# A change to a kernel

A Trainium2 kernel in raw Bass. Each change is traced through the code before it is run; then its result is given, and at the end why.

## The inputs

From the reference program:

~~~python
kernel_name = 'mk_gnn_resnorm_d4_gnn_r8_d339b7'
~~~

The reference program's inputs, by name, type and shape:

~~~text
x: float32 [6250, 128]
src: int32 [106250]
dst: int32 [106250]
edge_type_4: int32 [106250]
edge_weight1: float32 [106250, 1]
node_type_3: int32 [6250]
L0_gnn_W: float32 [128, 128]
L0_gnn_W_self: float32 [128, 128]
L0_gnn_a_in: float32 [4, 64]
L0_gnn_a_out: float32 [4, 64]
L0_gnn_bias: float32 [128]
L0_gnn_ln_gamma: float32 [128]
L0_gnn_ln_beta: float32 [128]
L1_gnn_W_in: float32 [3, 128, 128]
L1_gnn_b_in: float32 [3, 128]
L1_gnn_Wk: float32 [2, 3, 128, 128]
L1_gnn_bk: float32 [2, 3, 128]
L1_gnn_Wq: float32 [2, 3, 128, 128]
L1_gnn_bq: float32 [2, 3, 128]
L1_gnn_Wv: float32 [2, 3, 128, 128]
L1_gnn_bv: float32 [2, 3, 128]
L1_gnn_Wa: float32 [2, 3, 128, 128]
L1_gnn_ba: float32 [2, 3, 128]
L1_gnn_a_rel: float32 [2, 4, 4, 32, 32]
L1_gnn_m_rel: float32 [2, 4, 4, 32, 32]
L1_gnn_mu: float32 [2, 4, 4]
L1_gnn_skip: float32 [2, 3]
L2_gnn_W: float32 [128, 128]
L2_gnn_b: float32 [128]
L3_gnn_edge_w: float32 [1, 128]
L3_gnn_edge_b: float32 [128]
L3_gnn_w1: float32 [128, 128]
L3_gnn_b1: float32 [128]
L3_gnn_w2: float32 [128, 128]
L3_gnn_b2: float32 [128]
L3_gnn_res_w: float32 [128, 128]
L3_gnn_res_b: float32 [128]
L3_gnn_eps: float32 [1]
L3_gnn_gamma: float32 [128]
L3_gnn_beta: float32 [128]
~~~

## The kernel

This version passes the check below. Parts that the changes do not touch are left out, as marked.

~~~python
from contextlib import ExitStack
import concourse.bass as bass
from concourse import mybir
P = 128
N = 6250
E = 106250
D = 128
H = 4
HD = D // H
R = 4
T = 3
NB = -(-N // P)
NP = NB * P
EC = -(-E // (P * 16)) * 16
NT = 880
assert (P * EC + NB * (P - 1)) // P <= NT and P * EC >= E
NTP = 896
TB = NTP // 32
CH = 8
NI = NT // CH // 2
EI = EC // CH // 2
BIG = 1.0e30
RW = 4
# ... lines 24 to 31 left out
ds = bass.ds
class Space:
# ... lines 34 to 38 left out
    def __exit__(self, *a):
        self.ctx.__exit__(*a)
        if a[0] is None:
            self.nc.clear_and_free_semaphores(self.sems)
            self.nc.all_engine_barrier()
    def sb(self, name, shape, dt=F32):
        return self.ctx.enter_context(self.nc.sbuf_tensor(f"{self.tag}_{name}", shape, dt))
    def ps(self, name, shape, dt=F32):
        return self.ctx.enter_context(self.nc.psum_tensor(f"{self.tag}_{name}", shape, dt))
    def sem(self, name):
        self.sems.append(self.nc.alloc_semaphore(f"{self.tag}_{name}"))
        return self.sems[-1]
# ... lines 51 to 54 left out
        self.pool, self.sem = pool, sem
    def __call__(self):
        self.pool.sem_inc(self.sem, 1)
class Chain:
    def __init__(self, eng, sem):
        self.eng, self.sem, self.n = eng, sem, 0
    def __call__(self, ins):
        self.n += 1
        ins.then_inc(self.sem, 1)
        self.eng.wait_ge(self.sem, self.n)
def pairs(eng, count, chunk):
    for b in (0, 1):
        chunk(b, 0, b, True)
    with eng.Fori(1, count) as i:
        for b in (0, 1):
            chunk(i * 2 + b, i, b, False)
def tiles(eng, count, tile):
    for b in (0, 1):
        tile(b, 0, b, True)
    with eng.Fori(1, count // 2) as i:
        for b in (0, 1):
# ... lines 76 to 81 stand in the diff
    return v.tensor_scalar(out, in_, 1.0, None, ALU.mult)
def cols3(ap):
    return ap.rearrange("p (a b) -> p a b", b=1)
def load_inputs(nc, g, a):
    with Space(nc, "ld") as s:
        loaded, made, chain, cast = s.sem("loaded"), s.sem("made"), s.sem("chain"), s.sem("cast")
# ... lines 88 to 94 left out
        def _(sp):
# ... lines 96 to 103 left out
            sp.dma_start(g.EW[0:full, :], w[0:full * EC].rearrange("(p c) -> p c", c=EC)).then_inc(loaded, 16)
            sp.dma_start(g.EW[full:full + 1, 0:E - full * EC],
# ... lines 106 to 112 left out
        def _(pool):
            pool.memset(g.ident[:, :], 0.0).then_inc(made, 1)
            pool.iota(g.iota[:, :], pattern=[[1, P]], base=0, channel_multiplier=0,
# ... lines 116 to 123 left out
        def _(v):
# ... lines 125 to 127 left out
            v.memset(g.EW[:, :], 0.0)
# ... lines 129 to 133 left out
            v.tensor_copy(g.iota_b[:, :], g.iota[:, :])
            v.tensor_copy(g.ident_b[:, :], g.ident[:, :])
            v.wait_ge(loaded, 12 * 16)
            for k in (0, 1):
                v.tensor_copy(g.NODE[:, k, :], keys[:, k, :])
                v.tensor_scalar(lo[:, :], keys[:, k, :], P - 1, None, ALU.bitwise_and)
                link(v.tensor_scalar(hi[:, :], keys[:, k, :], 7, None, ALU.arith_shift_right))
                v.tensor_copy(g.DIG[:, k, :, 0], lo[:, :])
                link(v.tensor_copy(g.DIG[:, k, :, 1], hi[:, :]))
# ... lines 143 to 145 left out
def count_keys(nc, g, k, tag):
    with Space(nc, tag) as s:
        staged, hot, counted = s.sem("staged"), s.sem("hot"), s.sem("counted")
        chain, summed, made = s.sem("chain"), s.sem("summed"), s.sem("made")
        dig = s.sb("dig", [P, 2, CH, 2])
# ... lines 151 to 155 left out
        end = s.sb("end", [P, NB])
        diag = s.sb("diag", [NB, NB])
        endc = s.sb("endc", [NB, 1])
        first = s.sb("first", [NB, NT])
        full = s.sb("full", [NB, NT])
        pc = s.ps("pc", [P, 512])
        pt = s.ps("pt", [P, 512])
# ... lines 163 to 171 left out
        def _(v):
            v.memset(zero[:, :], 0.0).then_inc(hot, 1)
            def chunk(c, i, b, first):
                move(v, dig[:, b, :, :], g.DIG[:, k, ds(c * CH, CH), :]).then_inc(staged, 1)
                v.wait_ge(staged, c + 1)
                if not first:
                    v.wait_ge(counted, c - 1)
                for j in range(CH):
                    v.tensor_scalar(olo[:, b, j, :], g.iota_b[:, :], dig[:, b, j, 0:1], None, ALU.is_equal)
                    last = v.tensor_scalar(ohi[:, b, j, :], g.iota_b[:, 0:NB], dig[:, b, j, 1:2], None, ALU.is_equal)
                last.then_inc(hot, 1)
            pairs(v, EI, chunk)
            link = Chain(v, chain)
            v.wait_ge(counted, 2 * EI + 1)
            link(v.tensor_copy(g.CNT[:, k, :], pc[:, 0:NB]))
            v.wait_ge(summed, 2)
# ... lines 188 to 197 left out
            v.tensor_scalar(full[:, :], first[:, :], endc[:, 0:1], None, ALU.is_ge).then_inc(summed, 1)
            v.wait_ge(summed, 5)
# ... lines 200 to 208 left out
        def _(pe):
            pe.wait_ge(hot, 1)
            pe.matmul(pc[:, 0:NB], zero[:, :], zero[:, 0:NB], start=True, stop=False, skip_group_check=True)
            def chunk(c, i, b, first):
                pe.wait_ge(hot, c + 2)
                for j in range(CH):
                    last = pe.matmul(pc[:, 0:NB], olo[:, b, j, :], ohi[:, b, j, :], start=False, stop=False,
                                     skip_group_check=True)
                last.then_inc(counted, 1)
            pairs(pe, EI, chunk)
# ... lines 219 to 221 left out
            pe.matmul(pt[:, 0:NB], g.ones[:, :], g.CNT[:, k, :], start=True, stop=True).then_inc(summed, 1)
            pe.matmul(pu[:, 0:NB], g.before[:, :], g.CNT[:, k, :], start=True, stop=True).then_inc(summed, 1)
            pe.wait_ge(summed, 3)
            for q in (0, 1):
                pe.matmul(pn[:, q, 0:HT], g.ones[0:NB, :], full[:, q * HT:(q + 1) * HT],
                          start=True, stop=True).then_inc(summed, 1)
def place_edges(nc, g, k, slots, tag):
    with Space(nc, tag) as s:
        staged, hot, turned, copied_b = s.sem("staged"), s.sem("hot"), s.sem("turned"), s.sem("copied_b")
        copied_f, equal, kept, tally = s.sem("copied_f"), s.sem("equal"), s.sem("kept"), s.sem("tally")
        tallied, carried, seen_ok, found = s.sem("tallied"), s.sem("carried"), s.sem("seen_ok"), s.sem("found")
        picked, ranked, index_ok, small = s.sem("picked"), s.sem("ranked"), s.sem("index_ok"), s.sem("small")
        sent = [s.sem(f"sent{q}") for q in range(4)]
        cleared, reset_ok, zeroed = s.sem("cleared"), s.sem("reset_ok"), s.sem("zeroed")
        dig = s.sb("dig", [P, 2, CH, 2])
        rec = s.sb("rec", [P, 2, CH, RW])
# ... lines 238 to 242 left out
        before = s.sb("before", [P, CH, P])
# ... lines 244 to 251 left out
        pt = s.ps("pt", [P, 1, CH, P], BF16)
        pe_q = s.ps("pe_q", [P, CH, P])
        pd = s.ps("pd", [P, 2, 512])
        pr = s.ps("pr", [P, 2, 512])
# ... lines 256 to 263 left out
        @block.vector
        def _(v):
            v.memset(zrow[:, :], 0.0).then_inc(zeroed, 1)
            v.memset(reset[:, :, :], 1.0).then_inc(reset_ok, 1)
            v.wait_ge(reset_ok, 1)
            v.memset(reset[:, :, 0:1], 0.0)
# ... lines 270 to 293 stand in the diff
                v.tensor_copy(seq[:, b, :, 1:CH + 1],
                              pd[:, b, 0:CH * NB].rearrange("p (j h) -> p h j", j=CH)).then_inc(carried, 1)
                v.wait_ge(carried, c + 1)
                v.tensor_tensor_scan(seen[:, b, :, :].rearrange("p h j -> p (h j)"),
# ... lines 298 to 344 stand in the diff
                              start=True, stop=False)
# ... lines 346 to 352 stand in the diff
                act.wait_ge(turned, c + 1)
                if not first:
                    act.wait_ge(found, c - 1)
                act.activation(otb[:, b, :, :], pt[:, 0, :, :], ACT.Copy).then_inc(copied_b, 1)
                act.activation(otf[:, b, :, :], pt[:, 0, :, :], ACT.Copy).then_inc(copied_f, 1)
            pairs(act, EI, chunk)
        @block.gpsimd
        def _(pool):
            pool.wait_ge(cleared, 64)
            passed = Passed(pool, waited)
            def chunk(c, i, b, first):
                pool.wait_ge(index_ok, c + 1)
                for j in range(CH):
                    q = j % 4
                    pool.wait_ge(sent[q], (c * 2 + j // 4) * 16)
                    passed()
                    pool.indirect_dma_start(
                        out=slots[q], out_offset=bass.IndirectOffsetOnAxis(ap=idx[:, b, j:j + 1], axis=0),
                        in_=rec[:, b, j, :], in_offset=None).then_inc(sent[q], 16)
            pairs(pool, EI, chunk)
            for q in range(4):
                pool.wait_ge(sent[q], EC // 4 * 16)
def slot_tables(nc, g, k, slots, flags, tag):
    with Space(nc, tag) as s:
        loaded, chain, turned, back, out = s.sem("loaded"), s.sem("chain"), s.sem("turned"), s.sem("back"), s.sem("out")
        copied = s.sem("copied")
# ... lines 379 to 381 left out
        pt = s.ps("pt", [P, 2, 512])
# ... lines 383 to 394 left out
        def _(v):
# ... lines 396 to 411 left out
            link(v.tensor_copy(local4[:, :].rearrange("p (t h) -> p t h", h=H),
                               cols3(g.LOCAL[:, k, :]).to_broadcast([P, NTP, H])))
            v.wait_ge(copied, TB // 4)
# ... lines 415 to 425 left out
            for m in range(TB // 4):
                v.wait_ge(back, 2 + m)
                o = pt[:, m % 2, :].rearrange("p (t h) -> p t h", h=H)
                v.tensor_copy(g.LAST[:, k, m * P:(m + 1) * P], o[:, :, 0]).then_inc(copied, 1)
        @block.scalar
        def _(act):
            for m in range(TB // 4):
                act.wait_ge(turned, m + 1)
                act.activation(xl[:, m * 512:(m + 1) * 512], pt[:, m % 2, :], ACT.Copy).then_inc(copied, 1)
        @block.tensor
        def _(pe):
            pe.wait_ge(chain, 5)
            for m in range(TB // 4):
                if m >= 2:
                    pe.wait_ge(copied, m - 1)
# ... lines 441 to 443 left out
                last.then_inc(turned, 1)
            pe.wait_ge(back, 1)
            for m in range(TB // 4):
                pe.wait_ge(copied, TB // 4 if m < 2 else TB // 4 + m - 1)
# ... lines 448 to 451 left out
def edge_logits(nc, g, k, table, width, rowidx, node, nw, score, voff, stash, tag):
    with Space(nc, tag) as s:
        index_ok, gathered = s.sem("index_ok"), [s.sem(f"gathered{b}") for b in (0, 1)]
        stored = [s.sem(f"stored{b}") for b in (0, 1)]
        staged, hot, turned, copied, spread = (s.sem(x) for x in ("staged", "hot", "turned", "copied", "spread"))
        raw, kinked, logit = s.sem("raw"), s.sem("kinked"), s.sem("logit")
        G = s.sb("G", [P, 2, CH, width])
        idx = s.sb("idx", [P, 2, CH], U32)
        loc = s.sb("loc", [P, 2, CH])
        neg = s.sb("neg", [P, 2, CH])
        O = s.sb("O", [P, 2, CH, P], BF16)
        OT = s.sb("OT", [P, 2, CH, P])
        prod = s.sb("prod", [P, CH, nw])
        red = s.sb("red", [P, 2, CH, H])
        pt = s.ps("pt", [P, 2, CH, P], BF16)
        pe_x = s.ps("pe_x", [P, 2, CH, nw])
        waited = s.sem("waited")
        block = s.block()
        @block.gpsimd
        def _(pool):
            passed = Passed(pool, waited)
            def chunk(c, i, b, first):
                pool.wait_ge(index_ok, c + 1)
                if not first:
                    pool.wait_ge(logit, c - 1)
                    pool.wait_ge(stored[b], i * 16)
                passed()
                for j in range(CH):
                    pool.indirect_dma_start(
                        out=G[:, b, j, :], out_offset=None, in_=table,
                        in_offset=bass.IndirectOffsetOnAxis(ap=idx[:, b, j:j + 1], axis=0)).then_inc(gathered[b], 16)
            pairs(pool, NI, chunk)
        @block.sync
        def _(sp):
            def chunk(c, i, b, first):
                sp.wait_ge(gathered[b], i * (16 * CH) + 16 * CH)
                sp.dma_start(stash[ds(c, 1), :, :].rearrange("o p (j w) -> (o p) j w", j=CH),
                             G[:, b, :, voff:voff + D]).then_inc(stored[b], 16)
            pairs(sp, NI, chunk)
            for b in (0, 1):
# ... lines 492 to 521 stand in the diff
                    v.wait_ge(raw, c + 1)
                    v.scalar_tensor_tensor(out=red[:, b, :, :], in0=prod[:, :, :], scalar=0.2, in1=prod[:, :, :],
                                           op0=ALU.mult, op1=ALU.max).then_inc(kinked, 1)
                else:
                    v.tensor_tensor(prod[:, :, :], pe_x[:, b, :, :], sc, ALU.mult).then_inc(raw, 1)
                    v.wait_ge(raw, c + 1)
                    v.tensor_reduce(red[:, b, :, :], prod[:, :, :].rearrange("p j (h d) -> p j h d", h=H),
                                    AX.X, ALU.add).then_inc(kinked, 1)
# ... lines 530 to 555 stand in the diff
        staged, hot, moved, kept, chain, init = (s.sem(x) for x in ("staged", "hot", "moved", "kept", "chain", "init"))
        fl = g.MX[:, :, :].rearrange("p t h -> p (t h)")
        mt = g.ACC[:, :, :].rearrange("p n w -> p (n w)")[:, 0:NT * (H + 1)].rearrange("p (t h) -> p t h", h=H + 1)
        xt = s.sb("xt", [P, TB * P])
        fw = s.sb("fw", [P, NTP, H + 1])
        loc = s.sb("loc", [P, 2, CH])
        OL = s.sb("OL", [P, 2, CH, P])
        fs = s.sb("fs", [P, 2, CH, H + 1])
        pt = s.ps("pt", [P, 2, 512])
        pm = s.ps("pm", [P, 2, 512])
# ... lines 566 to 573 left out
        def _(act):
            for m in range(M4):
                act.wait_ge(turned, m + 1)
                act.activation(xt[:, m * 512:(m + 1) * 512], pt[:, m % 2, :], ACT.Copy).then_inc(copied, 1)
            for m in range(M4):
                act.wait_ge(back, m + 1)
                act.activation(fw[:, m * P:(m + 1) * P, 0:H],
                               pt[:, m % 2, :].rearrange("p (t h) -> p t h", h=H), ACT.Copy).then_inc(taken, 1)
        @block.vector
        def _(v):
            v.memset(fw[:, :, H:H + 1], 1.0).then_inc(init, 1)
            v.wait_ge(loaded, 16)
            v.wait_ge(copied, M4)
# ... lines 587 to 609 stand in the diff
            link(v.tensor_tensor(mt[:, :, 0:H], mt[:, :, 0:H],
                                 mt[:, :, H:H + 1].to_broadcast([P, NT, H]), ALU.add))
            for h in range(H):
                v.tensor_tensor_scan(g.MX[:, 0:NT, h], g.TF[:, k, 0, :], mt[:, :, h], -BIG, ALU.add, ALU.max)
            link(v.memset(loc[:, :, :], 0.0))
# ... lines 615 to 617 left out
            link(v.tensor_tensor(g.MX[:, 0:NT, :], g.MX[:, 0:NT, :], mt[:, :, 0:H], ALU.max))
        @block.tensor
        def _(pe):
            for m in range(M4):
                if m >= 2:
                    pe.wait_ge(copied, m - 1)
# ... lines 624 to 626 left out
                last.then_inc(turned, 1)
# ... lines 628 to 635 left out
            def chunk(c, i, b, first):
                pe.wait_ge(hot, c + 1)
                if not first:
                    pe.wait_ge(kept, c - 1)
                for j in range(CH):
                    last = pe.matmul(pm[:, b, j * (H + 1):(j + 1) * (H + 1)], OL[:, b, j, :], fs[:, b, j, :],
                                     start=True, stop=True)
                last.then_inc(moved, 1)
            pairs(pe, NI, chunk)
def agg_cell(pa, b, j):
    return pa[:, b, j // 3, (j % 3) * (D + H):(j % 3 + 1) * (D + H)]
# ... lines 647 to 654 stand in the diff
        O = s.sb("O", [P, 2, CH, P])
# ... lines 656 to 751 stand in the diff
        index_ok, gathered = s.sem("index_ok"), [s.sem(f"gathered{b}") for b in (0, 1)]
        staged, hot, summed, added, put = (s.sem(x) for x in ("staged", "hot", "summed", "added", "put"))
        G = s.sb("G", [P, 2, CH, D + H])
        idx = s.sb("idx", [P, 2, CH], U32)
        loc = s.sb("loc", [P, 2, CH])
        O = s.sb("O", [P, 2, CH, P])
        pa = s.ps("pa", [P, 2, 3, 512])
# ... lines 759 to 762 left out
        def _(pool):
            passed = Passed(pool, waited)
            def chunk(c, i, b, first):
                pool.wait_ge(index_ok, c + 1)
                if not first:
                    pool.wait_ge(summed, c - 1)
                passed()
                for j in range(CH):
                    pool.indirect_dma_start(
                        out=G[:, b, j, 0:D], out_offset=None, in_=table,
                        in_offset=bass.IndirectOffsetOnAxis(ap=idx[:, b, j:j + 1], axis=0)).then_inc(gathered[b], 16)
            pairs(pool, NI, chunk)
        @block.scalar
        def _(act):
            def chunk(c, i, b, first):
                if not first:
                    act.wait_ge(gathered[b], i * (16 * CH))
                act.activation(idx[:, b, :], g.OTHER[:, k, ds(c * CH, CH)], ACT.Copy).then_inc(index_ok, 1)
                if weight:
                    if not first:
                        act.wait_ge(summed, c - 1)
                    act.activation(G[:, b, :, D:D + 2], cols3(g.WEIGHT[:, ds(c * CH, CH)]).to_broadcast([P, CH, 2]),
                                   ACT.Copy).then_inc(put, 1)
            pairs(act, NI, chunk)
        @block.vector
        def _(v):
            def one_hots(c, b, first):
                move(v, loc[:, b, :], g.LOCAL[:, k, ds(c * CH, CH)]).then_inc(staged, 1)
                v.wait_ge(staged, c + 1)
                if not first:
                    v.wait_ge(summed, c - 1)
                for j in range(CH):
                    last = v.tensor_scalar(O[:, b, j, :], g.iota[:, :], loc[:, b, j:j + 1], None, ALU.is_equal)
                last.then_inc(hot, 1)
            def add_up(c, b):
                bins = nc.values_load_multi_w_load_instructions(
                    g.BINI[0:1, k, ds(c * CH, CH)], engines=[v.engine], min_val=0, max_val=NB - 1,
                    skip_runtime_bounds_check_because="the table is cut at the last bin")[1]
                v.wait_ge(summed, c + 1)
                for j in range(CH):
                    if not (isinstance(c, int) and c == 0 and j == 0):
                        v.wait_ge(added, c * CH + j)
                    a = g.ACC[:, ds(bins[j], 1), 0:w]
                    v.tensor_tensor(a, a, agg_cell(pa, b, j)[:, 0:w], ALU.add).then_inc(added, 1)
            def chunk(c, i, b, first):
                one_hots(c, b, first)
                if not (first and b == 0):
                    add_up(c - 1, 1 - b)
            pairs(v, NI, chunk)
            add_up(2 * NI - 1, 1)
            v.wait_ge(added, NT)
        @block.tensor
        def _(pe):
            def chunk(c, i, b, first):
                pe.wait_ge(hot, c + 1)
                pe.wait_ge(gathered[b], i * (16 * CH) + 16 * CH)
                if weight:
                    pe.wait_ge(put, c + 1)
                if not first:
                    pe.wait_ge(added, (c - 1) * CH)
                for j in range(CH):
                    last = pe.matmul(agg_cell(pa, b, j)[:, 0:w], O[:, b, j, :], G[:, b, j, 0:w], start=True, stop=True)
                last.then_inc(summed, 1)
# ... lines 826 to 830 left out
def attention_tables(nc, g, a, table, tag):
    with Space(nc, tag) as s:
        loaded, cleared = s.sem("loaded"), s.sem("cleared")
        held, turned, copied, made, scored, evac, packed = (s.sem(x) for x in (
# ... lines 835 to 841 left out
        pt = s.ps("pt", [P, 2, 512])
# ... lines 843 to 847 left out
        def _(sp):
            sp.wait_ge(cleared, 1)
            with nc.allow_non_contiguous_dma(reason="attention vectors into a block diagonal, once"):
                for v_, vec in enumerate((a.a_in, a.a_out)):
                    for h in range(H):
                        for half in (0, 1):
                            col = (half * 2 + v_) * H + h
                            sp.dma_start(A[h * HD:(h + 1) * HD, col:col + 1],
                                         vec[h:h + 1, half * HD:(half + 1) * HD].rearrange("o d -> d o")).then_inc(loaded, 16)
            sp.dma_start(W[:, 0, :], a.W).then_inc(loaded, 16)
            sp.dma_start(W[:, 1, :], a.W_self).then_inc(loaded, 16)
            def tile(n, i, b, first):
                sp.wait_ge(packed, n + 1)
                sp.dma_start(table[ds(n * P, P), :], row[:, b, :]).then_inc(stored[b], 16)
# ... lines 862 to 865 left out
        def _(v):
            v.memset(A[:, :], 0.0).then_inc(cleared, 1)
            def tile(n, i, b, first):
                if not first:
                    v.wait_ge(turned, n - 1)
                move(v, xs[:, b, :], g.X[:, ds(n, 1), :]).then_inc(held, 1)
# ... lines 872 to 880 left out
        def _(act):
            def tile(n, i, b, first):
                act.wait_ge(turned, n + 1)
                act.activation(xt[:, b, :], pt[:, b, 0:P], ACT.Copy).then_inc(copied, 1)
                act.wait_ge(made, n + 1)
                act.activation(ht[:, b, :], pb[:, b, 0:P], ACT.Copy).then_inc(evac, 1)
            tiles(act, NB, tile)
        @block.tensor
        def _(pe):
            pe.wait_ge(loaded, 16 * 18)
            def tile(n, i, b, first):
                pe.wait_ge(held, n + 1)
                pe.transpose(pt[:, b, 0:P], xs[:, b, :], g.ident[:, :]).then_inc(turned, 1)
                pe.wait_ge(copied, n + 1)
# ... lines 895 to 902 left out
def typed_product(nc, g, W, B, src, dst, tag):
    with Space(nc, tag) as s:
        loaded, masked, turned, copied, made, stored = (s.sem(x) for x in ("loaded", "masked", "turned", "copied", "made", "stored"))
# ... lines 906 to 912 left out
        pt = s.ps("pt", [P, 2, 512])
# ... lines 914 to 919 left out
        def _(v):
            def tile(n, i, b, first):
                if not first:
                    v.wait_ge(turned, n - 1)
                move(v, tm[:, b, :], g.TM[:, ds(n, 1), :]).then_inc(tms, 1)
# ... lines 925 to 929 left out
                move(v, dst[:, ds(n, 1), 0:D], pb[:, b, 0:D]).then_inc(stored, 1)
            tiles(v, NB, tile)
        @block.scalar
        def _(act):
            def tile(n, i, b, first):
                act.wait_ge(turned, n + 1)
# ... lines 936 to 938 left out
                act.activation(mt[:, b, :], pt[0:T, b, T * P:(T + 1) * P], ACT.Copy).then_inc(copied, 1)
            tiles(act, NB, tile)
        @block.tensor
        def _(pe):
            pe.wait_ge(loaded, 32)
            def tile(n, i, b, first):
                pe.wait_ge(masked, n + 1)
                if not first:
                    pe.wait_ge(copied, n - 1)
# ... lines 948 to 957 left out
def hgt_tables(nc, g, a, l, table, tag):
    with Space(nc, tag) as s:
        loaded, cleared, scaled = s.sem("loaded"), s.sem("cleared"), s.sem("scaled")
        masked, turned, copied, made, evac, spread, packed, tms, qdone = (s.sem(x) for x in (
# ... lines 962 to 972 left out
        pt = s.ps("pt", [P, 2, 512])
# ... lines 974 to 1133 left out
def attention_mean(v, link, g, eps, rec, dst):
    link(v.tensor_scalar(rec, g.ACC[:, :, D:D + H], eps, None, ALU.add))
    link(v.reciprocal(rec, rec))
    for h in range(H):
        last = v.tensor_tensor(dst[:, :, h * HD:(h + 1) * HD], g.ACC[:, :, h * HD:(h + 1) * HD],
                               rec[:, :, h:h + 1].to_broadcast([P, NB, HD]), ALU.mult)
    link(last)
def add_direction(nc, g, tag):
    with Space(nc, tag) as s:
        rec = s.sb("rec", [P, NB, H])
# ... lines 1144 to 1163 left out
def gelu_mean(nc, g, tag):
    c = 0.7978845608028654
    with Space(nc, tag) as s:
        rec = s.sb("rec", [P, NB, H])
# ... lines 1168 to 1203 left out
def gcn_table(nc, g, a, table, tag):
    with Space(nc, tag) as s:
        loaded, root, chain, held, turned, copied, made, packed, staged = (s.sem(x) for x in (
# ... lines 1207 to 1212 left out
        pt = s.ps("pt", [P, 2, 512])
# ... lines 1214 to 1302 left out
def gine_mlp(nc, g, a, tag):
    with Space(nc, tag) as s:
        loaded, held, turned, copied, made, relu, out, stored, b12 = (s.sem(x) for x in (
# ... lines 1306 to 1312 left out
        pt = s.ps("pt", [P, 2, 512])
# ... lines 1314 to 1367 left out
def close_l3(nc, g, a, out, tag):
    with Space(nc, tag) as s:
# ... lines 1370 to 1376 left out
        ps = s.ps("ps", [P, 512])
        block = s.block()
        jobs, sums, ends = [], [], []
# ... lines 1380 to 1435 left out
def gnn_kernel(nc, a, out):
    g = Args()
    with ExitStack() as ctx:
        def sb(name, shape, dt=F32):
            return ctx.enter_context(nc.sbuf_tensor(name, shape, dt))
# ... lines 1441 to 1444 left out
        g.ident_b = sb("ident_b", [P, P], BF16)
        g.iota = sb("iota", [P, P])
        g.iota_b = sb("iota_b", [P, P], BF16)
        g.before = sb("before", [P, P])
# ... lines 1449 to 1454 left out
        g.BINI = sb("BINI", [1, 2, NT], I32)
# ... lines 1456 to 1484 left out
        def attention(k, tag, *gather):
            with nc.sbuf_tensor(f"{tag}_LG", [P, NTP, H], F32) as lg, nc.sbuf_tensor(f"{tag}_MX", [P, NTP, H], F32) as mx:
# ... lines 1487 to 1498 left out
        with nc.sbuf_tensor("ACC0", [P, NB, D + H], F32) as acc:
# ... lines 1500 to 1506 left out
        for l in (0, 1):
            with nc.sbuf_tensor(f"ACC1{l}", [P, NB, D + H], F32) as acc:
# ... lines 1509 to 1513 left out
        with nc.sbuf_tensor("ACC2", [P, NB, D + H], F32) as acc:
# ... lines 1515 to 1558 left out
~~~

## The check

Each version is built for the chip and then run in the instruction-level simulator with its race detector on. The run must end, and the outputs must be finite and agree with the reference within bounds. A version can fail by a data race, a semaphore race, a deadlock, NaN or inf, wrong values, a read of memory that it has not written, or a refusal by the build. The simulator fills memory that was never written with NaN and refuses most reads of bytes that still belong to an earlier tile.

## Change 1, to the kernel above

~~~diff
--- before.py
+++ after.py
@@ -76,6 +76,25 @@
             tile(i * 2 + b, i, b, False)
     if count % 2:
         tile(count - 1, count // 2, 0, False)
+def old(c, by=2):
+    return not isinstance(c, int) or c >= by
+def pipeline(eng, n, *stages):
+    leads = [lead for _, lead in stages]
+    first, last = -max(leads), n - min(leads)
+    begin = (2 - min(leads) + 1) // 2
+    end = max((n - max(leads)) // 2, begin)
+    def step(s, i, b):
+        for stage, lead in stages:
+            if not isinstance(s, int) or 0 <= s + lead < n:
+                stage(s + lead, i + (b + lead) // 2, (b + lead) % 2)
+    for t in range(first, 2 * begin):
+        step(t, t // 2, t % 2)
+    if end > begin:
+        with eng.Fori(begin, end) as i:
+            for b in (0, 1):
+                step(i * 2 + b, i, b)
+    for t in range(2 * end, last):
+        step(t, t // 2, t % 2)
 def rows(dram):
     return dram.rearrange("(n p) w -> p n w", p=P)
 def move(v, out, in_):
@@ -270,24 +289,20 @@
             for j in range(CH):
                 v.tensor_copy(before[:, j, :], g.before[:, :])
             v.tensor_copy(seen[:, 1, :, CH], g.START[:, k, :]).then_inc(seen_ok, 1)
-            def chunk(c, i, b, first):
+            def stage(c, i, b):
                 move(v, dig[:, b, :, :], g.DIG[:, k, ds(c * CH, CH), :]).then_inc(staged, 1)
-                if not first:
-                    v.wait_ge(counted_free, c - 1)
+            def one_hots(c, i, b):
                 v.wait_ge(staged, c + 1)
+                if old(c):
+                    v.wait_ge(found, c - 1)
                 for j in range(CH):
                     v.tensor_scalar(olo[:, b, j, :], g.iota_b[:, :], dig[:, b, j, 0:1], None, ALU.is_equal)
                     last = v.tensor_scalar(ohi[:, b, j, :], g.iota_b[:, 0:NB], dig[:, b, j, 1:2], None, ALU.is_equal)
                 last.then_inc(hot, 1)
-                if not first:
-                    for q in range(4):
-                        v.wait_ge(sent[q], i * 2 * 16 * 2)
-                move(v, rec[:, b, :, 0], g.NODE[:, 1 - k, ds(c * CH, CH)])
-                v.tensor_scalar(rec[:, b, :, 1], dig[:, b, :, 0], 1.0, None, ALU.add)
-                move(v, rec[:, b, :, 2], g.ET[:, ds(c * CH, CH)])
-                move(v, rec[:, b, :, 3], g.EW[:, ds(c * CH, CH)])
+            def keep_earlier(c, i, b):
                 v.wait_ge(equal, c + 1)
                 v.tensor_tensor(bm[:, b, :, :], pe_q[:, :, :], before[:, :, :], ALU.mult).then_inc(kept, 1)
+            def count_up(c, i, b):
                 v.wait_ge(seen_ok, c + 1)
                 v.tensor_copy(seq[:, b, :, 0], seen[:, 1 - b, :, CH])
                 v.wait_ge(tally, c + 1)
@@ -298,47 +313,56 @@
                                      reset[:, :, :].rearrange("p h j -> p (h j)"),
                                      seq[:, b, :, :].rearrange("p h j -> p (h j)"), 0.0,
                                      ALU.mult, ALU.add).then_inc(seen_ok, 1)
+            def finish(c, i, b):
                 v.wait_ge(found, c + 1)
                 v.tensor_tensor(hits[:, b, :, :], pr[:, b, 0:CH * NB].rearrange("p (j h) -> p j h", j=CH),
                                 ohi[:, b, :, :], ALU.mult).then_inc(picked, 1)
+                if old(c):
+                    for q in range(4):
+                        v.wait_ge(sent[q], (c - 1) * (CH // 4 * 16))
+                move(v, rec[:, b, :, 0], g.NODE[:, 1 - k, ds(c * CH, CH)])
                 v.wait_ge(picked, c + 1)
                 v.tensor_reduce(pos[:, b, :], hits[:, b, :, :], AX.X, ALU.add).then_inc(ranked, 1)
+                v.tensor_scalar(rec[:, b, :, 1], g.DIG[:, k, ds(c * CH, CH), 0], 1.0, None, ALU.add)
                 v.wait_ge(ranked, c + 1)
                 v.tensor_copy(posi[:, b, 0, :], pos[:, b, :]).then_inc(small, 1)
+                move(v, rec[:, b, :, 2], g.ET[:, ds(c * CH, CH)])
                 v.wait_ge(small, c * 2 + 1)
                 v.tensor_scalar(posi[:, b, 1, :], posi[:, b, 0, :], P - 1, None, ALU.bitwise_and)
                 v.tensor_scalar(posi[:, b, 2, :], posi[:, b, 0, :], 7, None, ALU.arith_shift_right).then_inc(small, 1)
+                move(v, rec[:, b, :, 3], g.EW[:, ds(c * CH, CH)])
                 v.wait_ge(small, c * 2 + 2)
                 v.scalar_tensor_tensor(out=idx[:, b, :], in0=posi[:, b, 1, :], scalar=float(NT),
                                        in1=posi[:, b, 2, :], op0=ALU.mult, op1=ALU.add).then_inc(index_ok, 1)
-            counted_free = found
-            pairs(v, EI, chunk)
+            pipeline(v, 2 * EI, (finish, -1), (one_hots, 1), (keep_earlier, 0), (count_up, 0), (stage, 2))
         @block.tensor
         def _(pe):
-            def chunk(c, i, b, first):
+            def turn_and_tally(c, i, b):
                 pe.wait_ge(hot, c + 1)
-                if not first or b:
+                if old(c, 1):
                     pe.wait_ge(copied_f, c)
                     pe.wait_ge(copied_b, c)
                 for j in range(CH):
                     last = pe.transpose(pt[:, 0, j, :], olo[:, b, j, :], g.ident_b[:, :])
                 last.then_inc(turned, 1)
-                if not first:
-                    pe.wait_ge(seen_ok, c)
+                if old(c):
+                    pe.wait_ge(carried, c - 1)
                 for j in range(CH):
                     last = pe.matmul(pd[:, b, j * NB:(j + 1) * NB], olo[:, b, j, :], ohi[:, b, j, :],
                                      start=True, stop=True)
                 last.then_inc(tally, 1)
+            def equal_digits(c, i, b):
                 pe.wait_ge(copied_b, c + 1)
-                if not first or b:
+                if old(c, 1):
                     pe.wait_ge(kept, c)
                 for j in range(CH):
                     last = pe.matmul(pe_q[:, j, :], otb[:, b, j, :], otb[:, b, j, :], start=True, stop=True)
                 last.then_inc(equal, 1)
+            def find(c, i, b):
                 pe.wait_ge(copied_f, c + 1)
                 pe.wait_ge(kept, c + 1)
                 pe.wait_ge(seen_ok, c + 2)
-                if not first:
+                if old(c):
                     pe.wait_ge(picked, c - 1)
                 for j in range(CH):
                     pe.matmul(pr[:, b, j * NB:(j + 1) * NB], otf[:, b, j, :], seen[:, b, :, j],
@@ -346,7 +370,7 @@
                     last = pe.matmul(pr[:, b, j * NB:(j + 1) * NB], bm[:, b, j, :], ohi[:, b, j, :],
                                      start=False, stop=True)
                 last.then_inc(found, 1)
-            pairs(pe, EI, chunk)
+            pipeline(pe, 2 * EI, (turn_and_tally, 1), (find, 0), (equal_digits, 1))
         @block.scalar
         def _(act):
             def chunk(c, i, b, first):
@@ -492,30 +516,31 @@
                 sp.wait_ge(stored[b], NI * 16)
         @block.scalar
         def _(act):
-            def chunk(c, i, b, first):
-                if not first:
+            def index(c, i, b):
+                if old(c):
                     act.wait_ge(gathered[b], i * (16 * CH))
                 act.activation(idx[:, b, :], rowidx[:, ds(c * CH, CH)], ACT.Copy).then_inc(index_ok, 1)
+            def copy(c, i, b):
                 act.wait_ge(turned, c + 1)
-                if not first:
+                if old(c):
                     act.wait_ge(spread, c - 1)
                 act.activation(OT[:, b, :, :], pt[:, b, :, :], ACT.Copy).then_inc(copied, 1)
-            pairs(act, NI, chunk)
+            pipeline(act, 2 * NI, (copy, 0), (index, 2))
         @block.vector
         def _(v):
-            def chunk(c, i, b, first):
+            def stage(c, i, b):
                 move(v, loc[:, b, :], g.LOCAL[:, k, ds(c * CH, CH)]).then_inc(staged, 1)
+            def one_hots(c, i, b):
                 v.wait_ge(staged, c + 1)
-                if not first:
+                if old(c):
                     v.wait_ge(turned, c - 1)
                 v.tensor_scalar(neg[:, b, :], loc[:, b, :], 0.0, BIG, ALU.min, ALU.mult)
                 for j in range(CH):
                     last = v.tensor_scalar(O[:, b, j, :], g.iota_b[:, :], loc[:, b, j:j + 1], None, ALU.is_equal)
                 last.then_inc(hot, 1)
+            def logits(c, i, b):
                 v.wait_ge(spread, c + 1)
                 v.wait_ge(gathered[b], i * (16 * CH) + 16 * CH)
-                if not (first and b == 0):
-                    v.wait_ge(logit, c)
                 sc = G[:, b, :, score:score + nw]
                 if nw == H:
                     v.tensor_tensor(prod[:, :, :], pe_x[:, b, :, :], sc, ALU.add).then_inc(raw, 1)
@@ -530,26 +555,27 @@
                 v.wait_ge(kinked, c + 1)
                 v.tensor_tensor(g.LG[:, ds(c * CH, CH), :], red[:, b, :, :],
                                 cols3(neg[:, b, :]).to_broadcast([P, CH, H]), ALU.add).then_inc(logit, 1)
-            pairs(v, NI, chunk)
+            pipeline(v, 2 * NI, (one_hots, 1), (logits, 0), (stage, 2))
         @block.tensor
         def _(pe):
-            def chunk(c, i, b, first):
+            def turn(c, i, b):
+                pe.wait_ge(hot, c + 1)
+                if old(c):
+                    pe.wait_ge(copied, c - 1)
+                for j in range(CH):
+                    last = pe.transpose(pt[:, b, j, :], O[:, b, j, :], g.ident_b[:, :])
+                last.then_inc(turned, 1)
+            def to_edges(c, i, b):
                 bins = nc.values_load_multi_w_load_instructions(
                     g.BINI[0:1, k, ds(c * CH, CH)], engines=[pe.engine], min_val=0, max_val=NB - 1,
                     skip_runtime_bounds_check_because="the table is cut at the last bin")[1]
-                pe.wait_ge(hot, c + 1)
-                if not first:
-                    pe.wait_ge(copied, c - 1)
-                for j in range(CH):
-                    last = pe.transpose(pt[:, b, j, :], O[:, b, j, :], g.ident_b[:, :])
-                last.then_inc(turned, 1)
                 pe.wait_ge(copied, c + 1)
-                if not first:
+                if old(c):
                     pe.wait_ge(logit, c - 1)
                 for j in range(CH):
                     last = pe.matmul(pe_x[:, b, j, :], OT[:, b, j, :], node[:, ds(bins[j], 1), :], start=True, stop=True)
                 last.then_inc(spread, 1)
-            pairs(pe, NI, chunk)
+            pipeline(pe, 2 * NI, (turn, 1), (to_edges, 0))
 def segment_max(nc, g, k, flags, tag):
     with Space(nc, tag) as s:
         loaded, turned, copied, scanned, back, taken = (s.sem(x) for x in ("loaded", "turned", "copied", "scanned", "back", "taken"))
@@ -587,23 +613,21 @@
             v.tensor_tensor_scan(xt[:, :], fl, xt[:, :], -BIG, ALU.add, ALU.max).then_inc(scanned, 1)
             v.wait_ge(taken, M4)
             v.wait_ge(init, 1)
-            def chunk(c, i, b, first):
+            def stage(c, i, b):
                 move(v, loc[:, b, :], g.LAST[:, k, ds(c * CH, CH)]).then_inc(staged, 1)
-                if not first:
+            def one_hots(c, i, b):
+                v.wait_ge(staged, c + 1)
+                if old(c):
                     v.wait_ge(moved, c - 1)
-                v.wait_ge(staged, c + 1)
                 move(v, fs[:, b, :, :], fw[:, ds(c * CH, CH), :])
                 for j in range(CH):
                     last = v.tensor_scalar(OL[:, b, j, :], g.iota[:, :], loc[:, b, j:j + 1], None, ALU.is_equal)
                 last.then_inc(hot, 1)
-                if not (first and b == 0):
-                    keep(c - 1, 1 - b)
-            def keep(c, b):
+            def keep(c, i, b):
                 v.wait_ge(moved, c + 1)
                 move(v, mt[:, ds(c * CH, CH), :],
-                              pm[:, b, 0:CH * (H + 1)].rearrange("p (j h) -> p j h", j=CH)).then_inc(kept, 1)
-            pairs(v, NI, chunk)
-            keep(2 * NI - 1, 1)
+                     pm[:, b, 0:CH * (H + 1)].rearrange("p (j h) -> p j h", j=CH)).then_inc(kept, 1)
+            pipeline(v, 2 * NI, (one_hots, 1), (keep, 0), (stage, 2))
             link = Chain(v, chain)
             v.wait_ge(kept, 2 * NI)
             link(v.tensor_scalar(mt[:, :, H], mt[:, :, H], -1.0, BIG, ALU.add, ALU.mult))
@@ -647,8 +671,9 @@
 def edge_sums(nc, g, k, stash, tag):
     with Space(nc, tag) as s:
         arrived = [s.sem(f"arrived{b}") for b in (0, 1)]
-        staged, hot, turned, copied, spread = (s.sem(x) for x in ("staged", "hot", "turned", "copied", "spread"))
+        staged, hot, turned, copied, spread, wide = (s.sem(x) for x in ("staged", "hot", "turned", "copied", "spread", "wide"))
         shifted, powered, weighted, summed, added, init = (s.sem(x) for x in ("shifted", "powered", "weighted", "summed", "added", "init"))
+        mx_ok = s.sem("mx_ok")
         V = s.sb("V", [P, 2, CH, D])
         WV = s.sb("WV", [P, 2, CH, D + H])
         loc = s.sb("loc", [P, 2, CH])
@@ -656,96 +681,105 @@
         OB = s.sb("OB", [P, 2, CH, P], BF16)
         OT = s.sb("OT", [P, 2, CH, P])
         sh = s.sb("sh", [P, 2, CH, H])
+        mx = s.sb("mx", [P, 2, CH, H])
         pt = s.ps("pt", [P, 1, CH, P], BF16)
         pe_x = s.ps("pe_x", [P, 512])
         pa = s.ps("pa", [P, 2, 3, 512])
         block = s.block()
+        NC = 2 * NI
         @block.sync
         def _(sp):
-            def chunk(c, i, b, first):
-                if not first:
-                    sp.wait_ge(weighted, c - 1)
+            def load(c, i, b):
+                if old(c):
+                    sp.wait_ge(weighted, (c - 1) * CH)
                 sp.dma_start(V[:, b, :, :].rearrange("p j w -> p (j w)"),
                              stash[ds(c, 1), :, :].rearrange("o p w -> (o p) w")).then_inc(arrived[b], 16)
-            pairs(sp, NI, chunk)
+            pipeline(sp, NC, (load, 0))
         @block.scalar
         def _(act):
-            def chunk(c, i, b, first):
+            def copies(c, i, b):
+                if old(c):
+                    act.wait_ge(spread, c - 1)
+                act.activation(mx[:, b, :, :], g.MX[:, ds(c * CH, CH), :], ACT.Copy).then_inc(mx_ok, 1)
                 act.wait_ge(turned, c + 1)
-                if not first:
-                    act.wait_ge(spread, c - 1)
                 act.activation(OT[:, b, :, :], pt[:, 0, :, :], ACT.Copy).then_inc(copied, 1)
+                if old(c):
+                    act.wait_ge(summed, (c - 1) * CH)
+                act.activation(O[:, b, :, :], OB[:, b, :, :], ACT.Copy).then_inc(wide, 1)
+            def power(c, i, b):
                 act.wait_ge(shifted, c + 1)
-                if not first:
-                    act.wait_ge(summed, c - 1)
                 act.activation(WV[:, b, :, D:D + H], sh[:, b, :, :], ACT.Exp).then_inc(powered, 1)
-            pairs(act, NI, chunk)
+            pipeline(act, NC, (copies, 0), (power, 0))
         @block.vector
         def _(v):
             v.memset(g.ACC[:, :, :], 0.0).then_inc(init, 1)
             v.wait_ge(init, 1)
-            def one_hots(c, b, first):
+            def stage(c, i, b):
                 move(v, loc[:, b, :], g.LOCAL[:, k, ds(c * CH, CH)]).then_inc(staged, 1)
+            def one_hots(c, i, b):
                 v.wait_ge(staged, c + 1)
-                if not first:
-                    v.wait_ge(summed, c - 1)
-                for j in range(CH):
-                    v.tensor_scalar(OB[:, b, j, :], g.iota_b[:, :], loc[:, b, j:j + 1], None, ALU.is_equal)
-                    last = v.tensor_scalar(O[:, b, j, :], g.iota[:, :], loc[:, b, j:j + 1], None, ALU.is_equal)
+                if old(c):
+                    v.wait_ge(turned, c - 1)
+                    v.wait_ge(wide, c - 1)
+                for j in range(CH):
+                    last = v.tensor_scalar(OB[:, b, j, :], g.iota_b[:, :], loc[:, b, j:j + 1], None, ALU.is_equal)
                 last.then_inc(hot, 1)
-            def add_up(c, b):
-                bins = nc.values_load_multi_w_load_instructions(
-                    g.BINI[0:1, k, ds(c * CH, CH)], engines=[v.engine], min_val=0, max_val=NB - 1,
-                    skip_runtime_bounds_check_because="the table is cut at the last bin")[1]
-                v.wait_ge(summed, c + 1)
-                for j in range(CH):
-                    if not (isinstance(c, int) and c == 0 and j == 0):
-                        v.wait_ge(added, c * CH + j)
-                    a = g.ACC[:, ds(bins[j], 1), :]
-                    v.tensor_tensor(a, a, agg_cell(pa, b, j), ALU.add).then_inc(added, 1)
-            def chunk(c, i, b, first):
-                one_hots(c, b, first)
+            def shift(c, i, b):
                 v.wait_ge(spread, c + 1)
+                if old(c):
+                    v.wait_ge(powered, c - 1)
                 v.tensor_tensor(sh[:, b, :, :], g.LG[:, ds(c * CH, CH), :],
                                 pe_x[:, 0:CH * H].rearrange("p (j h) -> p j h", j=CH), ALU.subtract).then_inc(shifted, 1)
-                if not (first and b == 0):
-                    add_up(c - 1, 1 - b)
-                v.wait_ge(arrived[b], i * 16 + 16)
-                v.wait_ge(powered, c + 1)
-                pw = WV[:, b, :, D:D + H].rearrange("p j (h o) -> p j h o", o=1)
-                for j in range(CH):
-                    last = v.tensor_tensor(WV[:, b, j, 0:D].rearrange("p (h d) -> p h d", h=H),
-                                           V[:, b, j, :].rearrange("p (h d) -> p h d", h=H),
-                                           pw[:, j, :, :].to_broadcast([P, H, HD]), ALU.mult)
-                last.then_inc(weighted, 1)
-            pairs(v, NI, chunk)
-            add_up(2 * NI - 1, 1)
+            def weigh_and_add(c, i, b, weigh=True):
+                if old(c, 1):
+                    bins = nc.values_load_multi_w_load_instructions(
+                        g.BINI[0:1, k, ds((c - 1) * CH, CH)], engines=[v.engine], min_val=0, max_val=NB - 1,
+                        skip_runtime_bounds_check_because="the table is cut at the last bin")[1]
+                if weigh:
+                    v.wait_ge(arrived[b], i * 16 + 16)
+                    v.wait_ge(powered, c + 1)
+                    if old(c):
+                        v.wait_ge(summed, (c - 1) * CH)
+                for j in range(CH):
+                    if weigh:
+                        v.tensor_tensor(WV[:, b, j, 0:D].rearrange("p (h d) -> p h d", h=H),
+                                        V[:, b, j, :].rearrange("p (h d) -> p h d", h=H),
+                                        WV[:, b, j, D:D + H].rearrange("p (h o) -> p h o", o=1).to_broadcast([P, H, HD]),
+                                        ALU.mult).then_inc(weighted, 1)
+                    if old(c, 1):
+                        v.wait_ge(summed, (c - 1) * CH + j + 1)
+                        if old(c, 2) or j:
+                            v.wait_ge(added, (c - 1) * CH + j)
+                        a = g.ACC[:, ds(bins[j], 1), :]
+                        v.tensor_tensor(a, a, agg_cell(pa, 1 - b, j), ALU.add).then_inc(added, 1)
+            pipeline(v, NC, (weigh_and_add, 0), (shift, 1), (one_hots, 2), (stage, 3))
+            weigh_and_add(NC, NI, 0, weigh=False)
             v.wait_ge(added, NT)
         @block.tensor
         def _(pe):
-            def sums(c, b, first):
-                pe.wait_ge(weighted, c + 1)
-                if not first:
-                    pe.wait_ge(added, (c - 1) * CH)
-                for j in range(CH):
-                    last = pe.matmul(agg_cell(pa, b, j), O[:, b, j, :], WV[:, b, j, :], start=True, stop=True)
-                last.then_inc(summed, 1)
-            def chunk(c, i, b, first):
+            def turn(c, i, b):
                 pe.wait_ge(hot, c + 1)
-                if not (first and b == 0):
+                if old(c, 1):
                     pe.wait_ge(copied, c)
                 for j in range(CH):
                     last = pe.transpose(pt[:, 0, j, :], OB[:, b, j, :], g.ident_b[:, :])
                 last.then_inc(turned, 1)
+            def to_edges(c, i, b):
                 pe.wait_ge(copied, c + 1)
-                if not (first and b == 0):
+                pe.wait_ge(mx_ok, c + 1)
+                if old(c, 1):
                     pe.wait_ge(shifted, c)
                 for j in range(CH):
-                    last = pe.matmul(pe_x[:, j * H:(j + 1) * H], OT[:, b, j, :], g.MX[:, ds(c * CH + j, 1), :],
-                                     start=True, stop=True)
+                    last = pe.matmul(pe_x[:, j * H:(j + 1) * H], OT[:, b, j, :], mx[:, b, j, :], start=True, stop=True)
                 last.then_inc(spread, 1)
-                sums(c, b, first)
-            pairs(pe, NI, chunk)
+            def sums(c, i, b):
+                pe.wait_ge(wide, c + 1)
+                for j in range(CH):
+                    if old(c) and j % 3 == 0:
+                        pe.wait_ge(added, (c - 2) * CH + min(j + 3, CH))
+                    pe.wait_ge(weighted, c * CH + j + 1)
+                    pe.matmul(agg_cell(pa, b, j), O[:, b, j, :], WV[:, b, j, :], start=True, stop=True).then_inc(summed, 1)
+            pipeline(pe, NC, (turn, 1), (to_edges, 1), (sums, 0))
 def plain_sums(nc, g, table, weight, tag):
     w = D + 2 if weight else D
     with Space(nc, tag) as s:
~~~

### Trace

1. The diff, hunk by hunk.
- Helpers `old` and `pipeline`.
- place_edges, vector: stages finish -1, one_hots +1, keep_earlier 0, count_up 0, stage +2. Touches dig, olo, ohi, rec, bm, seq, seen, idx and sent.
- place_edges, tensor: turn_and_tally +1, find 0, equal_digits +1. Touches pt, pd, pe_q, pr; the pd wait becomes `carried`.
- edge_logits: all three engines staged. `logit >= c` is removed; touches prod, red, neg, pe_x.
- segment_max: stage, one_hots, keep.
- edge_sums: new mx, mx_ok, wide. O is copied by ScalarE, and weighted and summed count per j. Adds interleave with weighing; touches pa, pe_x, pt.

2. `pipeline` numbers. EC = 832, EI = 52, n = 104. With leads -1..2, first = -2, begin = 2 and end = 51, so the loop covers s = 4..101 and the tail 102..104. At t = -2, stage gets c = 0, i = 0, b = 0; at t = -1 it gets c = 1, i = 0, b = 1. Finish in the loop starts at c = 3, so `old` on an expression is true rightly. For edge_sums n = 110, begin = 1, end = 53, tail 106..109. Indices hold.

3. Can place_edges deadlock? At vector step s, finish(s-1) needs `found >= s`. PE find(s-1) needs kept s and seen_ok s+1, both from vector step s-1, and follows turn(s), whose hot s+1 also comes from step s-1. equal(s) needs kept s, and keep_earlier(s) then gets equal s+1. ScalarE's copy for c needs found c-1, which is find(c-2). No cycle.

4. place_edges buffers. ohi and olo for c wait `found >= c-1`, and finish(c-2) reads ohi just before on the same queue, with picked waited. bm[b] at c: finish(c-1) has already waited found >= c, also at c = 103. pd[b]: `carried >= c-1` is the copy that reads pd of c-2. pr[b] has picked c-1; pe_q has kept c.

5. rec and idx: each chunk puts 2 DMAs, 32 counts, on each sent[q]. Chunk c-2 done is (c-1)*32, as written by `(c - 1) * (CH // 4 * 16)`. The pool waits for the full earlier count before each issue on a q, so only one DMA per semaphore is in flight, which respects the Trainium skill's DMA page on partial counts. rec columns are written ahead of the index_ok instruction on a strict FIFO engine. Closed.

6. edge_logits, removed `logit >= c`. Does prod get overwritten early? Its last reader carries kinked, which is waited. neg[b] for c is written after `staged >= c+1`, and stage(c) is queued behind logits(c-2). red[b] is covered by spread c+1, through hot c+1 of one_hots(c). ScalarE's index(c) waits gathered[b] at i*128 with the shifted i, that is chunk c-2. Those close.

7. edge_logits, pe_x [P, 2, CH, nw]. With nw == H each half is 8*4*4 = 128 bytes, so both halves fit in one 2 KiB bank. Can PE write half 1-b while VectorE reads half b? In the middle, to_edges(c+1) stands behind turn(c+2), whose hot c+3 is raised after logits(c); ordered. In the tail, to_edges(109) has no turn(110) before it. It waits copied 110 and logit 108, and the first traces to hot 110, raised by one_hots(109) at step 108 before logits(108). So nothing orders the read of pe_x[0] by logits(108) with the write of pe_x[1]. The old order had PE wait hot 110, raised after the previous logits. The call with nw == H is in left-out lines, so this rests on the printed branch.

8. segment_max. one_hots(c) waits moved c-1 before OL and fs; PE waits kept c-1 for pm[b], one bank each. keep(c) needs moved c+1, from hot one step earlier. Nothing open.

9. edge_sums, new names. mx[b] is written after spread c-1, and PE waits mx_ok c+1. O[b] is written after turned c+1 (so OB is complete) and summed (c-1)*8. OB rewrite waits turned and wide c-1. WV columns D: are written by power(c) after copies(c) waited summed (c-1)*8. sh[b] has powered c-1, and V[b] has weighted (c-1)*8. All have writers before readers.

10. edge_sums progress. shift(c) at vector step c-1 needs to_edges(c), at PE step c-1 before sums(c-1). That needs copied c+1, raised before the wide wait on summed. weigh_and_add(c) adds chunk c-1, all weighed in step c-1. No cycle; final added = 110*8 = 880 = NT.

11. pa banks. `agg_cell` puts cells 0,1,2 in one bank (132 fp32 each, 396 of 512), then 3-5, then 6-7. The write side is guarded per bank: `if old(c) and j % 3 == 0: pe.wait_ge(added, (c - 2) * CH + min(j + 3, CH))`. For c = 2, j = 0 it waits added 3, the three cells of that bank read.

12. Read side of the same bank. At vector step c = 1, j = 0: `v.wait_ge(summed, (c - 1) * CH + j + 1)` is summed >= 1, so only matmul 0 of chunk 0 must be done. The read is of cell 0 in pa[:, 0, 0]. Matmuls 1 and 2 of chunk 0 write cells 1 and 2 of that very bank, raising summed to 2 and 3. Does another wait cover them? weigh(1) waits arrived, and powered 2, which comes from shift(1) via spread 2; to_edges(1) sits before sums(0) on PE. The summed wait in weigh for c is (c-1)*8, chunk c-2 only. None reaches matmul 1 of chunk c-1.

13. The middle trip c = 10: summed >= 73 against matmuls raising 74 and 75, same gap. The final call c = 110: summed >= 873 with matmuls 874 and 875 in the bank, no intervening stages. The old code waited for the whole chunk, `summed >= c+1`. The Trainium skill's PSUM page makes a TensorE write and a VectorE read of one bank and quadrant collide even at disjoint columns, and asks for guards by bank.

14. Weighing. Deadlocks, counts and byte-level hazards close. Two bank-level orders are missing: cell reads in edge_sums, on every trip, and the last trip of narrow edge_logits. In practice PE may well run ahead, so a check that only catches actual overlap could let it through. The forecast is a PSUM bank conflict, first met in whichever of these the detector reaches.

Verdict before the run: it fails with a data race (chance of passing: 45 in 100).

### Result

The version failed with a data race.

~~~text
PsumBankConflict: PSUM bank conflict (core 0): DVE READ(l0i_log_pe_x) and the earlier PE WRITE(l0i_log_pe_x) both use PSUM bank 2, partitions 0-31, and nothing orders them: the earlier instruction is PE instruction #12064 and engine DVE is only synchronized with PE instructions through #12056.
Prior Instruction I-4276 :  PE Matmult out=[dt.float32@l0i_log_pe_x_set+60:[[64, 128], [1, 4]]] in=[dt.float32@NS_set:R[PE_tmp_4274][[392, 128], [1, 4]], dt.float32@l0i_log_OT_set+1920:[[2048, 128], [1, 128]]] start_tensor_calc=True stop_tensor_calc=True tile_size=(128, 128) tile_position=(0, 0)  update:S[l0i_log_spread]++1
Current Instruction I-3724 : DVE TensorTensor wait:S[l0i_log_gathered0]>=7040 out=[dt.float32@l0i_log_prod_set:[[32, 128], [1, 32]]] in=[dt.float32@l0i_log_pe_x_set:[[64, 128], [1, 32]], dt.float32@l0i_log_G_set+128:[[2176, 128], [136, 8], [1, 4]]] op=AluOpType.add  update:S[l0i_log_raw]++1
~~~

## Trying a fix

Step 7 found it: PE's +60 is pe_x half 1, cell 7, chunk 109; the DVE read waiting gathered0 >= 7040 is chunk 108. `to_edges` must wait `logit >= c`. Steps 12 and 13 name the same slip in `edge_sums`: each add must wait for its bank's last matmul.

~~~diff
--- before.py
+++ after.py
@@ -571,6 +571,6 @@
                     skip_runtime_bounds_check_because="the table is cut at the last bin")[1]
                 pe.wait_ge(copied, c + 1)
-                if old(c):
-                    pe.wait_ge(logit, c - 1)
+                if old(c, 1):
+                    pe.wait_ge(logit, c)
                 for j in range(CH):
                     last = pe.matmul(pe_x[:, b, j, :], OT[:, b, j, :], node[:, ds(bins[j], 1), :], start=True, stop=True)
@@ -748,5 +748,5 @@
                                         ALU.mult).then_inc(weighted, 1)
                     if old(c, 1):
-                        v.wait_ge(summed, (c - 1) * CH + j + 1)
+                        v.wait_ge(summed, (c - 1) * CH + min(j - j % 3 + 3, CH))
                         if old(c, 2) or j:
                             v.wait_ge(added, (c - 1) * CH + j)
~~~

Chunk 109's matmuls now follow the logit of chunk 108; that logit needs only `spread` 109, raised earlier, so no cycle arises. The add thresholds become 3, 6 and 8 within a chunk, all reachable because the previous vector step weighed every cell. Counts and PSUM space stay unchanged. The remaining risk is a fault in the phases after `l0i_log`, which this run had not reached, chiefly the rebuilt `edge_sums`. Chance of passing: 85 in 100.

The patched version passed the check.

The run confirms the repair in the simulator; the patched version was not run on a chip. It proves neither hunk alone, and no run showed the `edge_sums` fault. Both close by order. `logit >= c` gives up only chunk 109's overlap, needlessly where nw = 128; one bank per `pe_x` half would keep it. The forecast's "needs only `spread` 109" is false: `logits(108)` also waits for `gathered[b]`, `raw` and `kinked`.

## Why change 1 failed

The deciding rule is in the message and on the Trainium skill's PSUM page: guard by bank and quadrant, not by address. The old kernel also let the two halves share a bank. There PE waited for `hot` 110 before its last matmuls, and VectorE raised it after the previous chunk's logits. That page says overlapping accesses raise `PSUM_COLLISION` and spoil readers' data, so on a chip the run could end with that error and wrong values.

The trace in hindsight. Step 7 decided it, and its doubt about the left-out narrow call is settled: the printed access has rows of 64 elements, so nw == H occurs.

Step 12 named a second gap, the per-cell `summed` wait in `edge_sums`. The failing run stopped before testing it. The patched version waits there for the last matmul of the cell's bank.

Step 14 left open which would be met first, and guessed that a check of actual overlap might let the change through. The message objects that nothing orders the two.

To carry over. When a loop is turned into a software pipeline, recheck the last trips, where a lookahead stage drops out and its wait with it. Check PSUM halves of a double buffer by bank, for the narrowest width.
